# A change to a kernel

A Trainium2 kernel in raw Bass. Each change is traced through the code before it is run; then its result is given, and at the end why.

## The kernel

This version passes the check below. Parts that the changes do not touch are left out, as marked.

~~~python
from contextlib import ExitStack
import concourse.bass as bass
from concourse import mybir
P = 128
TQ = 4
QE = TQ * P
GQ = 4
GP = GQ // 2
CT = 4
CN = CT * P
HEADS = 8
RJ = 8
# ... lines 13 to 19 left out
I32 = mybir.dt.int32
AX_X = mybir.AxisListType.X
# ... lines 22 to 27 left out
def wait(eng, sem, value):
    if isinstance(value, int) and value <= 0:
        return
    if isinstance(sem, Signal):
        eng.wait_ge(sem.sem, value + sem.base)
    else:
        eng.wait_ge(sem, value)
def counts(done):
    return done.sem if isinstance(done, Signal) else done
class Signal:
    def __init__(self, sem, base):
        self.sem, self.base = sem, base
class Steps:
    def __init__(self, eng, sem, pin):
        self.eng, self.sem, self.n, self.pin = eng, sem, 0, pin
    def did(self, ins):
        ins.then_inc(self.sem, 1)
        self.n += 1
    def settle(self):
        self.eng.wait_ge(self.sem, self.n)
def gnn_kernel(nc, N, E, dims, a):
    F = dims["F"]
    NT, QT, ET = node_tiles(N), q_tiles(N), edge_tiles(E)
    NP, NPQ, EP = NT * P, QT * P, ET * P
    NQ, NG = ET // TQ, ET // TQ // GQ
    NC = -(-NT // CT)
    QC = -(-QT // CT)
# ... lines 55 to 57 left out
    KV, PAIR = 2 * F, 2 * F
    SC = F + HEADS
    AGG = SC + 1
    ACC = NP + QE
    KB = 8
    assert KB * CT * KV <= ACC
    assert RP <= P and F % 32 == 0 and AGG <= P
    def tiles_of(c, n=NT):
        return range(c * CT, min(n, (c + 1) * CT))
    def upper(c):
        return sum(len(tiles_of(m)) > 2 for m in range(c + 1))
    def valid(c):
        return min(N, (c + 1) * CN) - c * CN
    def ready(c):
        left = N - min(N, (c + 1) * CN)
# ... lines 73 to 78 stand in the diff
    with ctx:
        def sb(name, shape, dt=F32):
            return ctx.enter_context(nc.sbuf_tensor(name, shape, dt))
        def sem(name):
            return ctx.enter_context(nc.semaphore(name))
# ... lines 84 to 87 left out
        kv_table = dram("kv_table", (NP, KV))
        q_table = dram("q_table", (NPQ, F))
        pair_table = dram("pair_table", (NP, PAIR))
        ci_table = dram("ci_table", (NP, F))
        h_table = dram("h_table", (NP, F))
        rank_rows = dram("rank_rows", (NQ, QE), BF16)
        keep_rows = dram("keep_rows", (NQ, QE), BF16)
        deg_row = dram("deg_row", (NT, P))
        ident = sb("ident", [P, P])
        iota_s = sb("iota_s", [P, P])
        iota_col = sb("iota_col", [P, 1])
        ones = sb("ones", [P, P])
        x_nodes = sb("x_nodes", [P, NT, F])
# ... lines 101 to 104 left out
        starts = sb("starts", [1, ET], I32)
        offs = sb("offs", [1, ET], I32)
# ... lines 107 to 109 left out
        acc = sb("acc", [P, ACC])
        acc_max = sb("acc_max", [P, ACC])
        spare = sb("spare", [P, 2 * NP])
# ... lines 113 to 127 left out
        rows = sb("rows", [P, GQ, TQ, KV])
# ... lines 129 to 132 left out
        h_new = sb("h_new", [P, 2, CT, F])
        half = sb("half", [P, 2, CT, F])
        z_inv = sb("z_inv", [P, CT, HEADS])
        stats = sb("stats", [P, 2, CT, BN_DIM])
        moments = sb("moments", [P, 2, CT, 2])
        dev = sb("dev", [P, 2, CT])
        stats_2 = sb("stats_2", [P, 2, CT, BN_DIM])
        moments_2 = sb("moments_2", [P, 2, CT, 2])
        dev_2 = sb("dev_2", [P, 2, CT])
        eps = sb("eps", [P, 1])
        small = sb("small", [P, 2, 2, CT])
        r_all = sb("r_all", [P, NT])
        s_all = sb("s_all", [P, NT])
        degree = sb("degree", [P, 4, NT])
        deg_t = sb("deg_t", [NT, P])
        deg_in, r_deg, c_in, c_out = (degree[:, m, :] for m in range(4))
        bn_stat = sb("bn_stat", [F, 2, NC, BN_DIM])
# ... lines 150 to 152 left out
        at = 0
        def carve(words):
            nonlocal at
            at += words
            return first_only[:, at - words:at]
        attr = carve(GQ * QE)[0:F1].rearrange("f (k e) -> f k e", k=GQ)
        rank_row = carve(GQ * QE // 2).bitcast(BF16).rearrange("p (k e) -> p k e", k=GQ)
        q_win = carve(GQ * TQ * F).rearrange("p (k j w) -> p k j w", k=GQ, j=TQ)
        pick = carve(2 * QE).rearrange("p (k e) -> p k e", k=2)
        at = 0
        keep_row = carve(GQ * QE // 2)[0:F].bitcast(BF16).rearrange("f (k e) -> f k e", k=GQ)
        scanned = carve(2 * QE)[0:F].rearrange("f (k e) -> f k e", k=2)
        last = carve(2 * QE).rearrange("p (k j e) -> p k j e", k=2, j=TQ)
# ... lines 166 to 171 stand in the diff
        r_wide = spare[0:F, NP:2 * NP]
        xu = spare[:, 0:NT * 2 * F].rearrange("p (t w) -> p t w", t=NT)
        at = NP
        W = RJ * P
        prep = [spare[:, at + m * W:at + (m + 1) * W] for m in range(3)]
        assert at + 3 * W + ET + 2 * NQ <= 2 * NP
        QB = 4
        assert QB * CT * F <= 3 * W
        q_all = spare[:, at:at + QB * CT * F].rearrange("p (b t w) -> p b t w", b=QB, t=CT)
        edge_i = prep[0][0:RP].bitcast(I32)
        rank_b = prep[2][0:RP, 0:W // 2].bitcast(BF16)
        edge_2 = prep[0][0:RP].bitcast(I32)
        prev_i = prep[1][0:RP].bitcast(I32)
        keep_b = prep[2][0:RP, 0:W // 2].bitcast(BF16)
        first_b = spare[:, at + 3 * W:at + 3 * W + ET].bitcast(I32)
        quad_i = spare[:, at + 3 * W + ET:at + 3 * W + ET + 2 * NQ].bitcast(I32).rearrange("p (m q) -> p m q", m=2)
        kv_out = acc[:, 0:KB * CT * KV].rearrange("p (b t w) -> p b t w", b=KB, t=CT)
        x_two = acc_max[:, 0:2 * F].rearrange("p (k f) -> p k f", k=2)
        x_two_t = acc_max[0:F1, 2 * F:2 * F + 2 * P].rearrange("f (k e) -> f k e", k=2)
        x_plus = acc_max[:, 2 * F + 2 * P:4 * F + 2 * P].rearrange("p (k f) -> p k f", k=2)
        gathered = acc_max[:, 4 * F + 2 * P:4 * F + 2 * P + 2 * CT * F].rearrange("p (b t f) -> p b t f", b=2, t=CT)
        bank = [ctx.enter_context(nc.psum_tensor(f"bank{n}", [P, 512], F32)) for n in range(8)]
        iota = bank[7][:, 0:P]
        hist = bank[6][:, 0:NT]
# ... lines 196 to 199 left out
        def over(v, n):
            return v.rearrange("p (t o) -> p t o", o=1).to_broadcast([P, v.shape[-1], n])
        iota_over = iota.rearrange("p (o e) -> p o e", o=1).to_broadcast([P, TQ, P])
        iota_over_hi = bank[7][:, 0:NT].rearrange("p (o e) -> p o e", o=1).to_broadcast([P, TQ, NT])
# ... lines 204 to 208 left out
        s_kv, s_edges, s_first, s_cols, s_src, s_quads = (sem(f"s_{n}") for n in ("kv", "edges", "first", "cols", "src", "quads"))
# ... lines 210 to 217 left out
        rows_in = sems("rows_in", GQ)
        attr_in, rank_in, keep_in = sems("attr_in", GP), sems("rank_in", GP), sems("keep_in", GP)
        win_in = sems("win_in", GQ)
        pick_done, q_done = sem("pick_done"), sem("q_done")
        prod_step, prod_done, score_step, clip_done, exp_done, msg_done = (
            sem(n) for n in ("prod_step", "prod_done", "score_step", "clip_done", "exp_done", "msg_done"))
# ... lines 224 to 235 stand in the diff
        node_var, node_dev = sem("node_var"), sem("node_dev")
        a_var, c_var, d_var, e_var = (Signal(node_var, m * NC) for m in range(4))
        a_dev, c_dev, d_dev, e_dev = (Signal(node_dev, m * NC) for m in range(4))
        e_var_2, e_dev_2 = sem("e_var_2"), sem("e_dev_2")
# ... lines 240 to 247 left out
        c_leak, c_act, c_scale, c_table, c_outs = sem("c_leak"), sem("c_act"), sem("c_scale"), sem("c_table"), sems("c_outs", 2)
        u_x, u_turned, u_cols, u_mm, u_done = (sem(f"u_{n}") for n in ("x", "turned", "cols", "mm", "done"))
        d_mm, d_sum, d_scale, d_table, d_outs = sem("d_mm"), sem("d_sum"), sem("d_scale"), sem("d_table"), sems("d_outs", 2)
# ... lines 251 to 255 left out
        assert QC - QUERIES <= PREP - 8 and NC <= PREP - 2 and PREP % GQ == 0
# ... lines 257 to 259 left out
        def rolled(eng, body, parts):
            for lo, hi, _, kind in parts:
                for i in range(lo, hi):
                    body(i, kind)
        PLAIN = [(0, 1, False, True), (1, TAIL, True, True), (TAIL, NG, False, True)]
        FIRST = [(0, PREP // GQ, False, True), (PREP // GQ, TAIL, True, True), (TAIL, NG, False, True)]
        SIDE = NT // GQ
        WITH_SIDE = [(0, 1, False, True), (1, SIDE, True, True), (SIDE, SIDE + 1, False, True),
                     (SIDE + 1, TAIL, True, False), (TAIL, NG, False, False)]
        def side_tile(q, kind):
            return kind and (not isinstance(q, int) or q < NT)
# ... lines 271 to 284 left out
        def rows_of(t, c, lo, hi):
            n = len(tiles_of(c))
            return t.rearrange("(t p) w -> p t w", p=P)[:, c * CT:c * CT + n, lo:hi]
# ... lines 288 to 291 left out
        def load_attr(sp, g, h):
            sp.dma_start(attr[0:F, 2 * h:2 * h + 2, :], a["attr_cols"][:, bass.ds(g * (2 * QE), 2 * QE)]).then_inc(attr_in[h], 16)
        def load_rank(sp, g, h):
            sp.dma_start(rank_row[:, 2 * h:2 * h + 2, :], pair_row(rank_rows, g).to_broadcast([P, 2 * QE])).then_inc(rank_in[h], 16)
        def load_keep(sp, g, h):
            sp.dma_start(keep_row[:, 2 * h:2 * h + 2, :], pair_row(keep_rows, g).to_broadcast([F, 2 * QE])).then_inc(keep_in[h], 16)
# ... lines 298 to 310 left out
        def store_pair(sp, c):
            n = len(tiles_of(c))
            wait(sp, a_x, c + 1)
            sp.dma_start(rows_of(pair_table, c, 0, F), x_nodes[:, c * CT:c * CT + n, :]).then_inc(x_outs[c % 2], 16)
            wait(sp, a_relu, c + 1)
            sp.dma_start(rows_of(pair_table, c, F, PAIR), half[:, c % 2, 0:n, :]).then_inc(relu_outs[c % 2], 16)
        def store_h(sp, c):
            wait(sp, d_table, c + 1)
            sp.dma_start(rows_of(h_table, c, 0, F), half[:, c % 2, 0:len(tiles_of(c)), :]).then_inc(d_outs[c % 2], 16)
        def store_out(sp, c):
            wait(sp, e_table, c + 1)
            n = len(tiles_of(c))
            sp.dma_start(a["out"][:, c * CT:c * CT + n, :], half[:, c % 2, 0:n, :]).then_inc(e_outs[c % 2], 16)
        @block.sync
        def _(sp):
# ... lines 326 to 331 left out
            def load_between(c):
# ... lines 333 to 339 left out
                if c == 3:
                    sp.dma_start(first_b, a["tile_first"].to_broadcast([P, ET])).then_inc(s_cols, 16)
                if c == 4:
                    sp.dma_start(rank_col[:].bitcast(I32), a["dst_cols"]).then_inc(s_cols, 16)
                if c == 5:
                    sp.dma_start(quad_i[:, 0, :], a["quad_first"].to_broadcast([P, NQ])).then_inc(s_quads, 16)
                    sp.dma_start(quad_i[:, 1, :], a["quad_before"].to_broadcast([P, NQ])).then_inc(s_quads, 16)
                if c == 6:
                    wait(sp, ranked, 1)
                    sp.dma_start(by_row(rank_rows), rank_b).then_inc(rows_out, 16)
                    sp.dma_start(beta[:], a["L3_gnn_beta"].rearrange("(o f) -> o f", o=1).to_broadcast([P, F])).then_inc(s_beta, 16)
# ... lines 351 to 383 left out
            def first_pass(i, kind):
                for h in range(GP):
                    g = i * GP + h
                    if not (static(i) and i == NG - 1):
# ... lines 388 to 397 left out
                        if static(i) and 0 < g < PREP // 2:
                            for c in (2 * g - 2, 2 * g - 1):
                                if c < NC:
                                    here = slice(c * CT, c * CT + len(tiles_of(c)))
                                    sp.dma_start(x_nodes[:, here, :], a["x_nodes"][:, here, :]).then_inc(s_nodes, 16)
                        if static(i) and g == 1:
                            sp.dma_start(rank_last[:].bitcast(I32), a["dst_next"]).then_inc(s_next, 16)
# ... lines 405 to 426 left out
            sp.dma_start(r_wide, deg_row.rearrange("(o t) p -> o (t p)", o=1).to_broadcast([F, NP])).then_inc(deg_in_wide, 16)
            def second_pass(i, kind):
                for h in range(GP):
                    g = i * GP + h
                    if not (static(i) and i == NG - 1):
                        wait(sp, scan_done, g * 2 + 2)
                        load_keep(sp, g + GP, h)
            rolled(sp, second_pass, COUNTED)
            for c in range(NC):
# ... lines 436 to 454 stand in the diff
        @block.gpsimd
        def _(pool):
            pool.memset(ident[:], 0.0).then_inc(made, 1)
            pool.wait_ge(made, 1)
            pool.affine_select(out=ident[:], in_=ident[:], compare_op=ALU.not_equal, fill=1.0, base=0,
                               pattern=[[-1, P]], channel_multiplier=1).then_inc(made, 1)
            pool.iota(iota_s[:], [[1, P]], base=0, channel_multiplier=0, allow_small_or_imprecise_dtypes=True).then_inc(made_col, 1)
            pool.iota(iota_col[:], [[0, 1]], base=0, channel_multiplier=1, allow_small_or_imprecise_dtypes=True).then_inc(made_col, 1)
            pool.wait_ge(made_col, 2)
            for n, (tile, value) in enumerate(((x_cols[F:F1, 4 * CN:NPQ], 1.0), (msg[:, :, :, SC:AGG], 1.0), (acc[:, KB * CT * KV:ACC], 0.0), (x_turn[F:F1, :], 1.0))):
                wait(pool, ready_p, n)
                pool.memset(tile, value).then_inc(ready_p, 1)
            pool.wait_ge(ready_p, 4)
# ... lines 468 to 478 stand in the diff
                wait(pool, c_slope, c + 1)
# ... lines 480 to 489 stand in the diff
            for c in range(NC):
                for m, lo in enumerate((0, 1, 4, 7, 10)):
                    if c == lo:
                        pe.wait_ge(x_in[m], 16)
# ... lines 494 to 498 left out
                for m, t in enumerate(tiles_of(c)):
                    mm = pe.matmul(bank[2 * (c % 2) + m // 2][:, (m % 2) * KV:(m % 2 + 1) * KV], x_cols[:, t * P:(t + 1) * P],
                                   w_kv, start=True, stop=True)
                mm.then_inc(kv_mm, 1)
            pe.wait_ge(s_weights, 16)
            def queries(c):
                wait(pe, q_scaled, c - 1)
                for m, t in enumerate(tiles_of(c, QT)):
                    mm = pe.matmul(bank[5 + c % 2][:, m * F:(m + 1) * F], x_cols[:, t * P:(t + 1) * P], w_q, start=True, stop=True)
                mm.then_inc(q_mm, 1)
            for c in range(QUERIES):
                queries(c)
            pe.wait_ge(kv_act, NC)
            pe.wait_ge(kv_dve, upper(NC - 1))
# ... lines 513 to 524 left out
            def offsets(q):
                _, at = nc.values_load_multi_w_load_instructions(offs[0:1, bass.ds(q * TQ, TQ)], engines=[pe.engine],
                                                                 min_val=0, max_val=QE - P, skip_runtime_bounds_check_because=NODES)
                return at
            def window(out, nrow, at, left, right):
                for j in range(TQ):
                    here = bass.ds(at[j], P) if j else slice(0, P)
                    mm = pe.matmul(out[0:nrow, here], left(j), right(j), start=(j == 0), stop=(j == TQ - 1), skip_group_check=True)
                return mm
            s0 = passes[0]
            def factors(q, i, k, js):
                if 0 in js:
                    wait(pe, attr_in[k // 2], (i + 1) * 16)
                    wait(pe, msg_done, q - 1)
                    wait(pe, pick_done, q + 1)
                    wait(pe, win_in[k], (i + 1) * 16 * TQ)
                for j in js:
                    pe.matmul(quad(bank[k % 2], F)[:, j, :], attr[:, k, j * P:(j + 1) * P], w_e, start=True, stop=True)
                    mm = pe.matmul(quad(bank[2 + k % 2], F)[:, j, :], pick[:, k % 2, j * P:(j + 1) * P], q_win[:, k, j, :], start=True, stop=True)
                if TQ - 1 in js:
                    mm.then_inc(q_done, 1)
            def aggregate0(q, k):
                at = offsets(q)
                wait(pe, same0_ready, q + 1)
                wait(pe, msg_done, q + 1)
                wait(pe, s0.copied, q)
                window(bank[4], AGG, at, lambda j: msg[:, k % 2, j, :], lambda j: same[:, k % 2, j, :]).then_inc(s0.agg_done.sem, 1)
            same0_ready = s0.same_done
            def turn_sums(c):
                wait(pe, s0.copied, ready(c) + 1)
# ... lines 555 to 565 left out
            def pool_x(c):
                wait(pe, a_cols, c + 1)
                for m, t in enumerate(tiles_of(c)):
                    mm = pe.matmul(bank[6][:, m * F:(m + 1) * F], x_turn[:, t * P:(t + 1) * P], w_pool, start=True, stop=True)
                mm.then_inc(a_pool, 1)
# ... lines 571 to 573 left out
            def first_pass(i, kind):
                for k in range(GQ):
# ... lines 576 to 592 left out
                    if query(q) is not None:
# ... lines 594 to 602 left out
                    turn_sums(c)
                for c in ripe(slot, 2):
                    turn_x(c)
                    pool_x(c)
            pe.wait_ge(deg_done, 1)
# ... lines 608 to 614 stand in the diff
                tr.then_inc(turn_done, 1)
            def back(q, k):
                wait(pe, scan_done, q + 1)
                wait(pe, peak_done, q)
                for j in range(TQ):
                    tr = pe.transpose(quad(bank[3], F)[:, j, :], scanned[:, k % 2, j * P:(j + 1) * P], ident[0:F, 0:F])
                tr.then_inc(back_done, 1)
            def sums(q, k, at):
                wait(pe, s1.same_done, q + 1)
                wait(pe, s1.copied, q)
                window(bank[2], F, at, lambda j: rows[:, k, j, 0:F], lambda j: same[:, k % 2, j, :]).then_inc(s1.agg_done.sem, 1)
            def count(q, k):
                for _, n, half_of in count_of(q, k):
                    wait(pe, hot_done, n + 1)
                    for j in range(TQ):
                        mm = pe.matmul(hist, hot_lo[:, half_of, j, :], hot_hi[:, half_of, j, :], start=(static(n) and n == 0 and j == 0),
                                       stop=(static(n) and n == NQ - 1 and j == TQ - 1), skip_group_check=True)
                    mm.then_inc(hist_done, 1)
            def select(q, k, at):
# ... lines 634 to 636 left out
                window(bank[4], F, at, lambda j: peak[:, j, :], lambda j: last[:, k % 2, j, :]).then_inc(sel_done, 1)
# ... lines 638 to 644 left out
            def norm_second(c):
# ... lines 646 to 650 left out
                pe.matmul(out, w_n2, acc_max[0:F, here], start=False, stop=True).then_inc(b_mm, 1)
# ... lines 652 to 677 left out
            for c in range(NC):
                wait(pe, c_leak, c + 1)
                wait(pe, c_act, c - 3)
                for m, t in enumerate(tiles_of(c)):
                    tr = pe.transpose(bank[(0, 1, 5, 6)[c % 4]][:, m * F:(m + 1) * F], acc[0:F, t * P:(t + 1) * P], ident[0:F, 0:F])
                tr.then_inc(c_turned, 1)
# ... lines 684 to 692 stand in the diff
                for m, t in enumerate(tiles_of(c)):
                    mm = pe.matmul(pair_of_banks[c % 2][m // 2][:, (m % 2) * 2 * F:(m % 2 + 1) * 2 * F], acc[0:nrow, t * P:(t + 1) * P],
                                   rhs[:], start=True, stop=True)
# ... lines 696 to 701 stand in the diff
                    if side_tile(q, kind):
                        wait(pe, u_x, q + 1)
                        wait(pe, u_done, q)
                        pe.transpose(bank[3][0:F, 0:P], x_two[:, k % 2, :], ident[:]).then_inc(u_turned, 1)
                    if static(q):
                        for c in ripe(q, 1):
                            wait(pe, s2.copied, ready(c) + 1)
                            products(c, F, rhs_4, d_sum, d_mm)
                    spread(s2, q, i, k)
# ... lines 711 to 722 stand in the diff
                    if static(q):
                        for c in ripe(q, 1):
# ... lines 725 to 730 stand in the diff
                products(c, F1, rhs_5, e_sum, e_mm)
        @block.scalar
        def _(act):
            act.preload_act_table_set("natural_log_exp_and_others")
            for c in range(NC):
# ... lines 736 to 738 left out
                act.copy(kv_out[:, c % KB, 0:n, :], bank[2 * (c % 2)][:, 0:n * KV].rearrange("p (t w) -> p t w", t=n)).then_inc(kv_act, 1)
            def queries(c):
# ... lines 741 to 743 left out
                act.mul(q_all[:, c % QB, 0:n, :], bank[5 + c % 2][:, 0:n * F].rearrange("p (t w) -> p t w", t=n), float(D) ** -0.5).then_inc(q_scaled, 1)
# ... lines 745 to 758 left out
            def spread(q, k, dst, nrow, src, part, summed, held, copied):
# ... lines 760 to 762 left out
                act.mul(part[0:nrow, k % 2:k % 2 + 1], dst[0:nrow, bass.ds(first, 1)], cont[0:nrow, bass.ds(q, 1)]).then_inc(counts(held), 1)
                wait(act, summed, q + 1)
                act.copy(dst[0:nrow, bass.ds(first + 1, QE - 1)], src[0:nrow, 1:QE])
                wait(act, held, q + 1)
                act.activation(dst[0:nrow, bass.ds(first, 1)], src[0:nrow, 0:1], ACT.Identity,
                               bias=part[0:nrow, k % 2:k % 2 + 1]).then_inc(counts(copied), 1)
            s0 = passes[0]
# ... lines 770 to 810 left out
            def first_pass(i, kind):
                for k in range(GQ):
# ... lines 813 to 815 left out
                    wait(act, clip_done, q + 1)
                    wait(act, s0.agg_done, q - 1)
                    act.activation(weight_of[k % 2], score[:], ACT.Exp)
                    act.activation(msg[:, k % 2, :, F:SC], score[:], ACT.Exp).then_inc(exp_done, 1)
# ... lines 820 to 836 left out
            act.copy(deg_t[:], bank[5][0:NT, 0:P]).then_inc(deg_copied, 1)
            s1 = passes[1]
# ... lines 839 to 842 left out
            def keep_part(c, second):
                wait(act, b_mm, 2 * c + 1 + second)
                act.copy(chunk(acc_max if second else acc, c), bank[5][0:F, 0:len(tiles_of(c)) * P]).then_inc(b_copy, 1)
# ... lines 846 to 873 left out
            def shifted(c):
                act.activation(chunk(acc_max, c), chunk(acc_max, c), ACT.Identity, bias=bn_a[:, 6:7], scale=bn_a[:, 1:2]).then_inc(c_part, 1)
            def table3(c):
                wait(act, c_scale, c + 1)
                wait(act, c_outs[c % 2], c // 2 * 16)
# ... lines 879 to 892 left out
            s2 = passes[2]
            def tile_row(t, q):
                return t[:, bass.ds(q, 1), :].rearrange("p o f -> p (o f)")
            def nodes4(slot):
                for c in ripe(slot, 1):
                    root(c, d_var, d_dev)
                for c in ripe(slot, 2):
                    wait(act, d_scale, c + 1)
                    wait(act, d_outs[c % 2], c // 2 * 16)
# ... lines 902 to 924 left out
            s3 = passes[3]
# ... lines 926 to 951 left out
        def _(dve):
# ... lines 953 to 956 left out
            def edge_rows():
                dve.wait_ge(s_edges, 16)
                by_tile = edge_i.rearrange("p (j e) -> p j e", j=RJ)
                dve.tensor_tensor(rank_b.rearrange("p (j e) -> p j e", j=RJ), by_tile, by_tile[:, :, 0:1].to_broadcast([RP, RJ, P]),
                                  ALU.subtract).then_inc(ranked, 1)
            def edge_columns():
# ... lines 963 to 968 left out
                dve.tensor_tensor(offs[:].rearrange("o (q t) -> o q t", t=TQ), by_quad, by_quad[:, :, 0:1].to_broadcast([1, NQ, TQ]),
                                  ALU.subtract).then_inc(offs_done, 1)
                dve.tensor_tensor(cont[:], quad_i[:, 0, :], quad_i[:, 1, :], ALU.is_equal).then_inc(offs_done, 1)
            def constants():
# ... lines 973 to 981 left out
                dve.sem_inc(prep_done, 1)
            for c in range(NC):
                n = len(tiles_of(c))
                if n > 2:
                    wait(dve, kv_mm, c + 1)
                    wait(dve, kv_outs[c % KB], c // KB * 16)
                    dve.tensor_copy(kv_out[:, c % KB, 2:n, :], bank[2 * (c % 2) + 1][:, 0:(n - 2) * KV].rearrange("p (t w) -> p t w", t=n - 2)).then_inc(kv_dve, 1)
# ... lines 989 to 998 left out
            dve.wait_ge(kv_act, NC)
            dve.memset(bank[2][:, TQ * F:QE], 0.0)
            dve.memset(bank[4][:], 0.0).then_inc(ready_v, 1)
            def ends(step):
# ... lines 1003 to 1012 left out
                if step == 3:
# ... lines 1014 to 1016 left out
                    dve.tensor_tensor(keep_b, edge_2, prev_i, ALU.is_equal).then_inc(ranked, 1)
# ... lines 1018 to 1035 left out
            s0 = passes[0]
            def picks(q, i, k):
                wait(dve, rank_in[k // 2], (i + 1) * 16)
                wait(dve, q_done, q - 1)
                dve.tensor_scalar(pick[:, k % 2, :], rank_row[:, k, :], iota_col[:, 0:1], None, ALU.is_equal).then_inc(pick_done, 1)
# ... lines 1041 to 1050 left out
            def norm_of(c, root, r, s):
                n = len(tiles_of(c))
                wait(dve, root, c + 1)
                st.did(dve.reciprocal(r, dev[:, c % 2, 0:n]))
                st.settle()
                if s is not None:
                    st.did(dve.scalar_tensor_tensor(out=s, in0=moments[:, c % 2, 0:n, 0], scalar=-1.0, in1=r, op0=ALU.mult, op1=ALU.mult))
                    st.settle()
            def nodes1(c):
                n = len(tiles_of(c))
                here = slice(c * CT, c * CT + n)
                turned = bank[5][:, 0:n * AGG].rearrange("p (t w) -> p t w", t=n)
                if c == 0:
                    dve.wait_ge(s_nodes, 16 * NC)
                wait(dve, a_turned, c + 1)
                st.did(dve.tensor_scalar(z_inv[:, 0:n, :], turned[:, :, F:SC], 1e-6, None, ALU.add))
                dve.tensor_copy(deg_in[:, here], turned[:, :, SC])
                st.settle()
                st.did(dve.reciprocal(z_inv[:, 0:n, :], z_inv[:, 0:n, :]))
                st.settle()
                st.did(dve.tensor_tensor(heads(turned[:, :, 0:F]), heads(turned[:, :, 0:F]),
                                         z_inv[:, 0:n, :].rearrange("p t (h o) -> p t h o", o=1).to_broadcast([P, n, HEADS, D]), ALU.mult))
                wait(dve, a_x, c - 1)
                st.settle()
                st.did(dve.tensor_tensor(h_new[:, c % 2, 0:n, :], turned[:, :, 0:F], x_nodes[:, here, :], ALU.add))
                st.settle()
                dve.sem_inc(a_sum, 1)
                moments_of(c, [h_new[:, c % 2, m, :] for m in range(n)], a_var)
            def scale1(c):
                n = len(tiles_of(c))
                wait(dve, a_x, c - 1)
                norm_of(c, a_dev, small[:, c % 2, 0, 0:n], small[:, c % 2, 1, 0:n])
                dve.sem_inc(a_scale, 1)
            def first_pass(i, kind):
                for k in range(GQ):
# ... lines 1086 to 1092 stand in the diff
                    dve.tensor_tensor(prod[:], quad(bank[k % 2], F), prod[:], ALU.mult).then_inc(prod_done, 1)
                    wait(dve, prod_done, q + 1)
                    dve.tensor_reduce(score[:], heads(prod[:]), AX_X, ALU.add).then_inc(score_step, 1)
                    wait(dve, score_step, q + 1)
                    dve.tensor_scalar(score[:], score[:], 5.0, -5.0, ALU.min, ALU.max).then_inc(clip_done, 1)
                    wait(dve, s0.agg_done, q - 1)
                    one_hot(same[:, k % 2], iota_over, rank_col, q, P).then_inc(s0.same_done.sem, 1)
                    for c in ripe(q, 2):
                        scale1(c)
                    wait(dve, exp_done, q + 1)
                    dve.tensor_tensor(heads(msg[:, k % 2, :, 0:F]), heads(rows[:, k, :, F:KV]),
                                      weight_of[k % 2].rearrange("p j (h o) -> p j h o", o=1).to_broadcast([P, TQ, HEADS, D]),
                                      ALU.mult).then_inc(msg_done, 1)
# ... lines 1106 to 1114 left out
            picks(0, 0, 0)
# ... lines 1116 to 1121 left out
            st.did(dve.tensor_scalar(deg_in, deg_in, 1.0, None, ALU.max))
            st.settle()
            st.did(dve.reciprocal(r_deg, deg_in))
            st.settle()
            dve.sem_inc(deg_done, 1)
            dve.wait_ge(deg_root, 1)
            st.did(dve.reciprocal(c_in, c_in))
            st.settle()
            s1 = passes[1]
            def means(c):
                wait(dve, s1.copied, ready(c) + 1)
                wait(dve, deg_in_wide, 16)
                dve.tensor_tensor(chunk(acc, c), chunk(acc, c), chunk(r_wide, c), ALU.mult).then_inc(b_mean, 1)
            def node_stats(c):
                wait(dve, b_copy, 2 * c + 2)
                dve.bn_stats(bn_stat[:, 0, c, :], acc[0:F, c * CN:c * CN + valid(c)])
                dve.bn_stats(bn_stat[:, 1, c, :], acc_max[0:F, c * CN:c * CN + valid(c)]).then_inc(b_stat, 1)
            def hots(q, k):
                for of, n, half_of in count_of(q, k):
                    wait(dve, hist_done, n - 1)
                    one_hot(hot_lo[:, half_of], iota_over, src_lo, of, P)
                    one_hot(hot_hi[:, half_of], iota_over_hi, src_hi, of, NT).then_inc(hot_done, 1)
            def second_pass(i, kind):
                for k in range(GQ):
                    q = i * GQ + k
                    wait(dve, s1.agg_done, q - 1)
                    one_hot(same[:, k % 2], iota_over, rank_col, q, P).then_inc(s1.same_done.sem, 1)
# ... lines 1149 to 1155 left out
                    dve.tensor_tensor_scan(scanned[:, k % 2, :], keep_row[:, k, :], bank[k % 2][0:F, :],
                                           0.0 if static(q) and q == 0 else scanned[:, (k - 1) % 2, QE - 1:QE],
                                           ALU.mult, ALU.max).then_inc(scan_done, 1)
# ... lines 1159 to 1172 left out
            wait(dve, b_stat, NC)
# ... lines 1174 to 1178 left out
            st.settle()
            st.did(dve.tensor_tensor(bn_a[:, 0:2], bn_a[:, 0:2], bn_par[:, 0:2], ALU.mult))
            st.settle()
            st.did(dve.tensor_tensor(bn_a[:, 2:4], bn_mv[:, :, 0], bn_a[:, 0:2], ALU.mult))
            st.settle()
            st.did(dve.tensor_tensor(bn_a[:, 4:6], bn_par[:, 2:4], bn_a[:, 2:4], ALU.subtract))
            st.settle()
            dve.tensor_tensor(bn_a[:, 6:7], bn_a[:, 4:5], bn_a[:, 5:6], ALU.add).then_inc(bn_done, 1)
            dve.wait_ge(ci_root, 1)
            st.did(dve.reciprocal(c_out, c_out))
            st.settle()
            def scale3(c):
                n = len(tiles_of(c))
                here = slice(c * CT, c * CT + n)
                norm_of(c, c_dev, r_all[:, here], s_all[:, here])
                wait(dve, c_table, c - 1)
                dve.tensor_tensor(small[:, c % 2, 0, 0:n], r_all[:, here], c_out[:, here], ALU.mult)
                dve.tensor_tensor(small[:, c % 2, 1, 0:n], s_all[:, here], c_out[:, here], ALU.mult).then_inc(c_scale, 1)
            def both(c):
                wait(dve, c_part, c + 1)
                dve.scalar_tensor_tensor(out=chunk(acc, c), in0=chunk(acc, c), scalar=bn_a[:, 0:1], in1=chunk(acc_max, c),
                                         op0=ALU.mult, op1=ALU.add).then_inc(c_both, 1)
# ... lines 1201 to 1203 left out
            for c in range(NC):
                n = len(tiles_of(c))
                here = slice(c * CT, c * CT + n)
                if c + 2 < NC:
                    both(c + 2)
                wait(dve, c_turned, c + 1)
                st.did(dve.tensor_tensor(x_nodes[:, here, :], bank[(0, 1, 5, 6)[c % 4]][:, 0:n * F].rearrange("p (t w) -> p t w", t=n),
                                         x_nodes[:, here, :], ALU.add))
                st.settle()
                dve.sem_inc(c_act, 1)
                moments_of(c, [x_nodes[:, t, :] for t in tiles_of(c)], c_var)
                if c > 0:
# ... lines 1216 to 1221 stand in the diff
                tiles = tiles_of(c)
                wait(dve, u_done, NT)
                wait(dve, d_mm, c + 1)
                for m, t in enumerate(tiles):
                    b = (bank[0], bank[1], bank[5], bank[6])[2 * (c % 2) + m // 2][:, (m % 2) * 2 * F:(m % 2 + 1) * 2 * F]
                    ins = dve.scalar_tensor_tensor(out=xu[:, t, :], in0=b, scalar=c_in[:, t:t + 1], in1=xu[:, t, :], op0=ALU.mult, op1=ALU.add)
                st.did(ins)
                st.settle()
                dve.sem_inc(d_sum, 1)
                moments_of(c, [xu[:, t, 0:F] for t in tiles], d_var)
            def scale4(c):
                here = slice(c * CT, c * CT + len(tiles_of(c)))
                norm_of(c, d_dev, r_all[:, here], s_all[:, here])
                dve.sem_inc(d_scale, 1)
            def third_pass(i, kind):
                for k in range(GQ):
# ... lines 1238 to 1243 stand in the diff
                        for c in ripe(q, 1):
                            nodes4(c)
            rolled(dve, third_pass, PLAIN)
            for slot in (NQ, NQ + 1):
# ... lines 1248 to 1251 left out
            s3 = passes[3]
# ... lines 1253 to 1255 left out
            def nodes5(c):
                wait(dve, v_done, NT)
                wait(dve, e_mm, c + 1)
                moments_of(c, [b[:, 0:F] for b in centred(c)], e_var)
            def sum5(c):
                tiles = tiles_of(c)
                norm_of(c, e_dev, r_all[:, c * CT:c * CT + len(tiles)], None)
                wait(dve, e_table, c - 1)
                for m, t in enumerate(tiles):
                    ins = dve.scalar_tensor_tensor(out=h_new[:, c % 2, m, :], in0=centred(c)[m][:, F:2 * F], scalar=r_all[:, t:t + 1],
                                                   in1=x_nodes[:, t, :], op0=ALU.mult, op1=ALU.add)
                st.did(ins)
                st.settle()
                dve.sem_inc(e_sum, 1)
                for m in range(len(tiles)):
                    ins = dve.bn_stats(stats_2[:, c % 2, m, :], h_new[:, c % 2, m, :])
                st.did(ins)
                st.settle()
# ... lines 1274 to 1276 left out
            def scale5(c):
# ... lines 1278 to 1280 left out
                st.did(dve.reciprocal(small[:, c % 2, 0, 0:n], dev_2[:, c % 2, 0:n]))
                st.settle()
                dve.scalar_tensor_tensor(out=small[:, c % 2, 1, 0:n], in0=moments_2[:, c % 2, 0:n, 0], scalar=-1.0,
                                         in1=small[:, c % 2, 0, 0:n], op0=ALU.mult, op1=ALU.mult).then_inc(e_scale, 1)
# ... lines 1285 to 1291 left out
            def fourth_pass(i, kind):
                for k in range(GQ):
                    q = i * GQ + k
                    wait(dve, s3.agg_done, q - 1)
                    for j in range(TQ):
# ... lines 1297 to 1302 stand in the diff
                                                 scalar=r_all[:, bass.ds(q, 1)], in1=beta_row, op0=ALU.mult, op1=ALU.add).then_inc(v_plus, 1)
                    if static(q):
                        nodes5_at(q)
            dve.wait_ge(s_weight, 16)
# ... lines 1307 to 1314 left out
def laid_out(inputs):
    import numpy as np
    x = np.asarray(inputs["x"])
    src, dst = np.asarray(inputs["src"]), np.asarray(inputs["dst"])
    attr, weight = np.asarray(inputs["edge_attr_96"]), np.asarray(inputs["edge_weight"])
    n, f = x.shape
    e = src.shape[0]
    nt, qt, et = node_tiles(n), q_tiles(n), edge_tiles(e)
    def padded(v, rows, value):
        out = np.full((rows,) + v.shape[1:], value, v.dtype)
        out[:v.shape[0]] = v
        return out
    xp = padded(x, qt * P, 0)
    dp = padded(dst, et * P, n)
    before = np.full((et * P,), -1, dst.dtype)
    before[1:] = dp[:-1]
    after = np.full((et * P,), -1, dst.dtype)
    after[:-1] = dp[1:]
    tiles = dp.reshape(et, P)
    return n, e, f, {
        "x_nodes": np.ascontiguousarray(xp[:nt * P].reshape(nt, P, f).transpose(1, 0, 2)),
        "x_cols": np.ascontiguousarray(xp.T),
        "dst_tiles": tiles,
        "dst_before": before.reshape(et, P),
        "dst_cols": np.ascontiguousarray(tiles.T),
        "dst_next": np.ascontiguousarray(after.reshape(et, P).T),
# ... lines 1341 to 1346 stand in the diff
        "weights": np.concatenate([np.concatenate([np.asarray(inputs[w]), np.asarray(inputs[b])[None] if b else np.zeros((1, f), x.dtype)])
                                   for w, b in _MATRICES], axis=1),
        "columns": np.stack([np.asarray(inputs[name]) for name in _COLUMNS], axis=1),
        **{name: np.ascontiguousarray(inputs[name]) for name in _ROWS},
    }
def kernel(**inputs):
# ... lines 1353 to 1362 left out
    return got.transpose(1, 0, 2).reshape(nt * P, f)[:n]
~~~

## The check

Each version is built for the chip and then run in the instruction-level simulator with its race detector on. The run must end, and the outputs must be finite and agree with the reference within bounds. A version can fail by a data race, a semaphore race, a deadlock, NaN or inf, wrong values, a read of memory that it has not written, or a refusal by the build. The simulator fills memory that was never written with NaN and refuses most reads of bytes that still belong to an earlier tile. The race detector takes semaphore waits and drains, with what follows from them, as order. Queue order serves between TensorE's matmuls and transposes, except in the row-tile case below; on another engine it does not order a compute instruction's write after an earlier compute instruction's read, whatever the distance. It also counts as data races, when nothing orders them, two engines on one PSUM bank and 32-partition quadrant, reads included; two matmuls from different row tiles of one tiling mode into one bank and quadrant; and two Pool instructions in which different Q7 cores both read or both write the same 16 partitions, the cores being counted from each operand's start partition. A wait on an engine's compute instruction covers its earlier compute instructions. Most reads of SBUF or PSUM bytes last written under another tensor's name are refused, padding included.

## Change 1, to the kernel above

~~~diff
--- before.py
+++ after.py
@@ -73,6 +73,22 @@
         return -(-(E - left) // QE) - 1
     TAIL = ready(0) // GQ
     assert TAIL > 14
+    EVERY = 3
+    PARTS = 3
+    START = NC + 2 + EVERY
+    picked = list(range(START, TAIL * GQ, EVERY))
+    piece_of = [NT * m // EVERY for m in range(EVERY + 1)]
+    order_of = {q: g for g, q in enumerate(picked)}
+    def piece(q):
+        for m in range(EVERY):
+            g = order_of.get(q + EVERY - m)
+            if g is not None:
+                return g, m
+        return None
+    def gathers(n, q):
+        return TQ - 1 if n > 1 and q in order_of else TQ
+    def arrivals(n, q):
+        return 16 * sum(gathers(m, p) for m in range(n + 1) for p in range(q % GQ, q + 1 if m == n else NQ, GQ))
     def ripe(slot, lag):
         return [c for c in range(NC) if ready(c) + lag == slot]
     ctx = ExitStack()
@@ -166,6 +182,21 @@
         peak = carve(TQ * F).rearrange("p (j f) -> p j f", j=TQ)
         hot_lo = carve(QE).bitcast(BF16).rearrange("p (k j e) -> p k j e", k=2, j=TQ)
         hot_hi = carve(TQ * 64).bitcast(BF16).rearrange("p (k j e) -> p k j e", k=2, j=TQ)[:, :, :, 0:NT]
+        FREE = 4 * F + 2 * P + 2 * CT * F
+        TW = PARTS * F // 2
+        NEAR = (ACC - FREE) // (TW * CT) * CT
+        near = acc_max[:, FREE:FREE + NEAR * TW].bitcast(BF16).rearrange("p (t w) -> p t w", t=NEAR)
+        at = 0
+        far = carve((NT - NEAR) * TW).bitcast(BF16).rearrange("p (t w) -> p t w", t=NT - NEAR)
+        stage = carve(2 * CT * F).rearrange("p (b t f) -> p b t f", b=2, t=CT)
+        left = carve(CT * F).rearrange("p (t f) -> p t f", t=CT)
+        src_row = carve(2 * P).bitcast(I32).rearrange("p (b e) -> p b e", b=2)
+        away = carve(P)
+        hundreds = carve(NT)
+        found = spare[:, NT * 2 * F:NT * 2 * F + NT * P // 2].bitcast(BF16).rearrange("p (t e) -> p t e", t=NT)
+        assert NT * 2 * F + NT * P // 2 <= 2 * NP
+        def exact(t, n=1):
+            return near[:, t:t + n, :] if t < NEAR else far[:, t - NEAR:t - NEAR + n, :]
         weight_col = src_hi
         x_cols = acc_max[0:F1, 0:NPQ]
         x_turn = spare[0:F1, 0:NP]
@@ -224,12 +255,16 @@
         turn_done, scan_done, back_done, peak_done, last_done, sel_done, hot_done, hist_done = (
             sem(n) for n in ("turn_done", "scan_done", "back_done", "peak_done", "last_done", "sel_done", "hot_done", "hist_done"))
         max_held, max_copied = sem("max_held"), sem("max_copied")
+        stage_in, src_in = Signal(attr_in[0], 16 * NG), Signal(rank_in[0], 16 * NG)
+        staged, away_done, found_done, found_used, fetched = (
+            Signal(x, NQ) for x in (prod_step, score_step, clip_done, exp_done, prod_done))
         edge_sems = [sem(n) for n in ("same_done", "agg_done", "held", "copied")]
         class Pass:
             def __init__(self, n):
                 self.n = n
                 self.same_done, self.agg_done, self.held, self.copied = (Signal(x, n * NQ) for x in edge_sems)
-                self.rows = n * NG * 16 * TQ
+                self.n = n
+                self.picks = (n - 2) * len(picked)
         passes = [Pass(n) for n in range(4)]
         a_turned, a_sum, a_scale, a_x, a_turned_x, a_cols, a_pool, a_relu = (
             sem(f"a_{n}") for n in ("turned", "sum", "scale", "x", "turned_x", "cols", "pool", "relu"))
@@ -436,19 +471,36 @@
                 wait(sp, c_table, c + 1)
                 sp.dma_start(rows_of(ci_table, c, 0, F), half[:, c % 2, 0:len(tiles_of(c)), :]).then_inc(c_outs[c % 2], 16)
             sp.dma_start(weight_col[:], a["weight_cols"]).then_inc(s_weight, 16)
+            def load_stage(n, c):
+                wait(sp, staged, (n - 2) * NC + c - 1)
+                m = len(tiles_of(c))
+                sp.dma_start(stage[:, c % 2, 0:m, :], rows_of(ci_table if n == 2 else h_table, c, 0, F)).then_inc(stage_in.sem, 16)
+            def load_sources(n, g):
+                wait(sp, away_done, (n - 2) * len(picked) + g - 1)
+                t = picked[g] * TQ + TQ - 1
+                sp.dma_start(src_row[:, g % 2, :], a["src_rows"][t:t + 1, :].to_broadcast([P, P])).then_inc(src_in.sem, 16)
+            def load_table(n, outs):
+                for b in range(2):
+                    wait(sp, outs[b], 16 * len(range(b, NC, 2)))
+                for c in range(NC):
+                    load_stage(n, c)
+                for g in range(len(picked)):
+                    load_sources(n, g)
+            load_table(2, c_outs)
             for slot in range(NQ + 2):
                 for c in ripe(slot, 2):
                     store_h(sp, c)
+            load_table(3, d_outs)
             for slot in range(NQ + 3):
                 for c in ripe(slot, 3):
                     store_out(sp, c)
             for b in range(2):
                 wait(sp, e_outs[b], 16 * len(range(b, NC, 2)))
-        def edge_pass_pool(pool, table, width, freed):
+        def edge_pass_pool(pool, n, table, width, freed):
             for q in range(NQ):
                 k = q % GQ
                 wait(pool, freed, q - GQ + 1)
-                for j in range(TQ):
+                for j in range(gathers(n, q)):
                     t = q * TQ + j
                     pool.indirect_dma_start(rows[:, k, j, 0:width], None, table,
                                             bass.IndirectOffsetOnAxis(ap=src_idx[:, t:t + 1], axis=0)).then_inc(rows_in[k], 16)
@@ -468,11 +520,11 @@
             pool.wait_ge(s_src, 16)
             for b in range(KB):
                 wait(pool, kv_outs[b], 16 * len(range(b, NC, KB)))
-            edge_pass_pool(pool, kv_table, KV, msg_done)
+            edge_pass_pool(pool, 0, kv_table, KV, msg_done)
             for b in range(2):
                 wait(pool, x_outs[b], 16 * len(range(b, NC, 2)))
                 wait(pool, relu_outs[b], 16 * len(range(b, NC, 2)))
-            edge_pass_pool(pool, pair_table, PAIR, passes[1].agg_done)
+            edge_pass_pool(pool, 1, pair_table, PAIR, passes[1].agg_done)
             for c in range(NC):
                 wait(pool, c_both, c + 1)
                 pool.tensor_scalar(chunk(acc_max, c), chunk(acc, c), 0.0, -0.99, ALU.min, ALU.mult).then_inc(c_slope, 1)
@@ -480,10 +532,10 @@
                 pool.tensor_tensor(chunk(acc, c), chunk(acc, c), chunk(acc_max, c), ALU.add).then_inc(c_leak, 1)
             for b in range(2):
                 wait(pool, c_outs[b], 16 * len(range(b, NC, 2)))
-            edge_pass_pool(pool, ci_table, F, passes[2].agg_done)
+            edge_pass_pool(pool, 2, ci_table, F, passes[2].agg_done)
             for b in range(2):
                 wait(pool, d_outs[b], 16 * len(range(b, NC, 2)))
-            edge_pass_pool(pool, h_table, F, passes[3].agg_done)
+            edge_pass_pool(pool, 3, h_table, F, passes[3].agg_done)
         @block.tensor
         def _(pe):
             pe.wait_ge(s_kv, 16)
@@ -608,7 +660,7 @@
             pe.transpose(bank[5][0:NT, 0:P], r_deg, ident[:]).then_inc(deg_turned, 1)
             s1 = passes[1]
             def turn_rows(q, i, k):
-                wait(pe, rows_in[k], s1.rows + (i + 1) * 16 * TQ)
+                wait(pe, rows_in[k], arrivals(1, q))
                 wait(pe, scan_done, q - 1)
                 for j in range(TQ):
                     tr = pe.transpose(bank[k % 2][0:F, j * P:(j + 1) * P], rows[:, k, j, F:PAIR], ident[:])
@@ -684,9 +736,21 @@
             def spread(s, q, i, k):
                 at = offsets(q)
                 wait(pe, s.same_done, q + 1)
-                wait(pe, rows_in[k], s.rows + (i + 1) * 16 * TQ)
+                wait(pe, rows_in[k], arrivals(s.n, q))
+                if q in order_of:
+                    wait(pe, fetched, s.picks + order_of[q] + 1)
                 wait(pe, s.copied, q - 1)
                 window(bank[2 + 2 * (k % 2)], F, at, lambda j: rows[:, k, j, 0:F], lambda j: same[:, k % 2, j, :]).then_inc(s.agg_done.sem, 1)
+            def fetch(s, q):
+                at = piece(q)
+                if at is None:
+                    return
+                g, m = at
+                wait(pe, found_done, (s.picks + g) * EVERY + m + 1)
+                for t in range(piece_of[m], piece_of[m + 1]):
+                    mm = pe.matmul(bank[0][:, 0:PARTS * F], found[:, t, :], exact(t)[:, 0, :], start=(t == 0), stop=(t == NT - 1),
+                                   skip_group_check=True)
+                mm.then_inc(found_used.sem, 1)
             pair_of_banks = ((bank[0], bank[1]), (bank[5], bank[6]))
             def products(c, nrow, rhs, freed, done):
                 wait(pe, freed, c - 1)
@@ -696,6 +760,7 @@
                 mm.then_inc(done, 1)
             s2 = passes[2]
             pe.wait_ge(ones_row, 1)
+            wait(pe, c_act, NC)
             def third_pass(i, kind):
                 for k in range(GQ):
                     q = i * GQ + k
@@ -711,12 +776,14 @@
                     if side_tile(q, kind):
                         wait(pe, u_cols, q + 1)
                         pe.matmul(bank[3][:, P:P + 2 * F], x_two_t[:, k % 2, :], rhs_u[:], start=True, stop=True).then_inc(u_mm, 1)
+                    fetch(s2, q)
             rolled(pe, third_pass, WITH_SIDE)
             for c in ripe(NQ, 1):
                 wait(pe, s2.copied, ready(c) + 1)
                 products(c, F, rhs_4, d_sum, d_mm)
             s3 = passes[3]
             pe.wait_ge(ones_row, 2)
+            wait(pe, d_sum, NC)
             def fourth_pass(i, kind):
                 for k in range(GQ):
                     q = i * GQ + k
@@ -725,6 +792,7 @@
                             wait(pe, s3.copied, ready(c) + 1)
                             products(c, F1, rhs_5, e_sum, e_mm)
                     spread(s3, q, i, k)
+                    fetch(s3, q)
             rolled(pe, fourth_pass, PLAIN)
             for c in ripe(NQ, 1):
                 wait(pe, s3.copied, ready(c) + 1)
@@ -1086,7 +1154,7 @@
                     q = i * GQ + k
                     if not (static(q) and q == NQ - 1):
                         picks(q + 1, i if k < GQ - 1 else i + 1, (k + 1) % GQ)
-                    wait(dve, rows_in[k], s0.rows + (i + 1) * 16 * TQ)
+                    wait(dve, rows_in[k], arrivals(0, q))
                     wait(dve, q_done, q + 1)
                     dve.tensor_tensor(prod[:], quad(bank[2 + k % 2], F), rows[:, k, :, 0:F], ALU.mult).then_inc(prod_step, 1)
                     wait(dve, prod_step, q + 1)
@@ -1216,6 +1284,41 @@
                     scale3(c - 1)
             scale3(NC - 1)
             s2 = passes[2]
+            def make_exact(s, c):
+                n = len(tiles_of(c))
+                x = stage[:, c % 2, 0:n, :]
+                part = [exact(c * CT, n)[:, :, m * F:(m + 1) * F] for m in range(PARTS)]
+                wait(dve, stage_in, ((s.n - 2) * NC + c + 1) * 16)
+                st.did(dve.tensor_copy(part[0], x))
+                st.settle()
+                st.did(dve.tensor_tensor(left[:, 0:n, :], x, part[0], ALU.subtract))
+                st.settle()
+                dve.sem_inc(staged.sem, 1)
+                st.did(dve.tensor_copy(part[1], left[:, 0:n, :]))
+                st.settle()
+                st.did(dve.tensor_tensor(part[2], left[:, 0:n, :], part[1], ALU.subtract))
+                st.settle()
+            def find(s, q):
+                at = piece(q)
+                if at is None:
+                    return
+                g, m = at
+                if m == 0:
+                    wait(dve, src_in, (s.picks + g + 1) * 16)
+                    st.did(dve.tensor_scalar(away, src_row[:, g % 2, :], iota_col[:, 0:1], None, ALU.subtract))
+                    st.settle()
+                    dve.sem_inc(away_done.sem, 1)
+                lo, hi = piece_of[m], piece_of[m + 1]
+                wait(dve, found_used, (s.picks + g - 1) * EVERY + m + 1)
+                dve.tensor_tensor(found[:, lo:hi, :], away.rearrange("p (o e) -> p o e", o=1).to_broadcast([P, hi - lo, P]),
+                                  over(hundreds[:, lo:hi], P), ALU.is_equal).then_inc(found_done.sem, 1)
+            def take(s, q, k):
+                n = s.picks + order_of[q]
+                wait(dve, found_used, (n + 1) * EVERY)
+                dve.tensor_reduce(rows[:, k, TQ - 1, 0:F], bank[0][:, 0:PARTS * F].rearrange("p (m f) -> p f m", m=PARTS), AX_X,
+                                  ALU.add).then_inc(fetched.sem, 1)
+            st.did(dve.tensor_scalar(hundreds, iota_s[:, 0:NT], float(P), None, ALU.mult))
+            st.settle()
             dve.memset(x_two_t[F:F1, :, :], 1.0).then_inc(ones_row, 1)
             dve.memset(acc[F:F1, 0:NP], 1.0).then_inc(ones_row, 1)
             def nodes4(c):
@@ -1238,6 +1341,11 @@
                     q = i * GQ + k
                     wait(dve, s2.agg_done, q - 1)
                     one_hot(same[:, k % 2], iota_over, rank_col, q, P).then_inc(s2.same_done.sem, 1)
+                    if q in order_of:
+                        take(s2, q, k)
+                    if 0 < q <= NC:
+                        make_exact(s2, q - 1)
+                    find(s2, q)
                     if static(q):
                         for c in ripe(q, 2):
                             scale4(c)
@@ -1297,6 +1405,11 @@
                         at = bass.ds(q * TQ + j, 1)
                         ins = dve.tensor_scalar(same[:, k % 2, j, :], iota_s[:], rank_col[:, at], weight_col[:, at], ALU.is_equal, ALU.mult)
                     ins.then_inc(s3.same_done.sem, 1)
+                    if q in order_of:
+                        take(s3, q, k)
+                    if 0 < q <= NC:
+                        make_exact(s3, q - 1)
+                    find(s3, q)
                     if side_tile(q, kind):
                         wait(dve, v_done, q - 1)
                         dve.scalar_tensor_tensor(out=x_plus[:, k % 2, :], in0=xu[:, bass.ds(q, 1), 0:F].rearrange("p o f -> p (o f)"),
@@ -1341,6 +1454,7 @@
         "tile_first": np.ascontiguousarray(tiles[:, 0]).reshape(1, et),
         "quad_first": np.ascontiguousarray(tiles[::TQ, 0]).reshape(1, et // TQ),
         "quad_before": np.ascontiguousarray(before.reshape(et, P)[::TQ, 0]).reshape(1, et // TQ),
+        "src_rows": padded(src, et * P, n).reshape(et, P),
         "src_cols": np.ascontiguousarray(padded(src, et * P, n).reshape(et, P).T),
         "weight_cols": np.ascontiguousarray(padded(weight, et * P, 0).reshape(et, P).T),
         "attr_cols": np.ascontiguousarray(padded(attr, et * P, 0).T),
~~~

### Trace

1. Hunks in order.
 - Constants: EVERY=3, PARTS=3, START=NC+5, `picked`, `piece`, `gathers`, `arrivals`.
 - Views: `near` in acc_max, `far`, `stage`, `left`, `src_row`, `away`, `hundreds` in first_only, `found` in spare.
 - Semaphores: `stage_in` on attr_in[0], `src_in` on rank_in[0], five Signals on pass-0 semaphores. `Pass.rows` becomes `picks`.
 - SP: `load_stage`, `load_sources`, `load_table`, called for passes 2 and 3.
 - Pool: `edge_pass_pool` skips the fourth gather for picked quads.
 - PE: waits use `arrivals`; `fetch` writes bank[0] columns 0:3F; waits on c_act and d_sum are added.
 - DVE: `make_exact`, `find`, `take`, `hundreds`.
 - Host: `src_rows`.

2. Do the gather counts still match? For pass 2, `arrivals(2, q)` adds 16*4 for every quad of slot k in passes 0 and 1, then 64 or 48 for each quad of slot k up to q. Pool issues `range(gathers(n, q))` under the same rule. With q=START, the last term is 48, as issued. A later batch in one slot waits `freed, q - GQ + 1`, so its increments cannot fill the wait for q. The rows semaphores close.

3. Are the borrowed bases right? `load_attr` and `load_rank` are one DMA per half per group, and the pass-0 waits `(i + 1) * 16` end at 16*NG. prod_step, score_step, clip_done, prod_done and exp_done each rise once per quad, to NQ. The bases agree.

4. Does the space fit? `F % 32 == 0` and `edge_attr_96` fit F=96; `KB * CT * KV <= ACC` then needs NT at least 44. With NT=47 as an example, NP=6016, FREE=384+256+768=1408, TW=144, NEAR=5120//576*4=32, so near ends at 1408+4608=6016, inside 6528. found ends at 47*192+47*64=12032, which equals 2*NP. The width of first_only is left out, so that sum cannot be formed.

5. Do `near` and bank[0] meet older users? near starts after `gathered`. Older chunks of acc_max are finished by c_leak, c_turned and c_act, through which DVE has gone. PE reaches bank[0] after `wait(pe, c_act, NC)`; in pass 3 after `wait(pe, d_sum, NC)`. Picks lie below TAIL*GQ <= ready(0), while `products` starts at ready(0)+1. Closed.

6. Run the fetch with NC=12: START=17. `piece(14)` gives (0,0), `piece(15)` (0,1), `piece(16)` (0,2). `make_exact` runs at q=1..12, so all tables exist before find at 14. At q=17 DVE takes g=0 after `found_used` reaches 3, then finds g=1, m=0. PE's fetch for g=1 waits on found_done 4, a DVE instruction after that take, so bank[0] is not restarted while being read. Piece bounds cover 0..NT, start only at t=0, stop at NT-1.

7. Can `away` be overwritten under its last reader? In the same example, at q=17 `find` writes away for g=1. The last reader was found_done 3; `take` waited found_used 3, which PE raises after waiting for found_done 3. Closed. `found` pieces wait on found_used of the previous pick. `rows[:, k, 3]` is written after `s2.agg_done, q - 1`, past the reader q-4, and PE waits on `fetched`.

8. Are the values right? away = src - p and hundreds = 128t, so equality marks node 128t+p. Three bf16 parts carry the fp32 value through successive remainders, and the reduce adds them in fp32. The products with ones are exact. The bf16 operands are legal for TensorE, and the reduce has one PSUM input.

9. Which DMAs can be in flight on stage_in? `wait(sp, staged, (n - 2) * NC + c - 1)`: for n=2, c=0 the value is -1, for c=1 it is 0, and `if isinstance(value, int) and value <= 0: return` drops both. SP issues stage DMA 0 and DMA 1 back to back, each `.then_inc(stage_in.sem, 16)` on the one attr_in[0]. The only gates before them, on c_outs, precede both.

10. What does the reader wait for? `make_exact(s2, 0)` at q=1: `wait(dve, stage_in, ((s.n - 2) * NC + c + 1) * 16)`, that is base+16. Total possible from DMA 0 and DMA 1 before DVE has staged anything is 32. The Trainium skill's DMA page says that completion is not FIFO per issuing engine and that two DMAs in flight on one semaphore can satisfy a wait before the earlier one has landed; it asks for one semaphore per in-flight slot. So base+16 can be met by parts of both or by DMA 1 alone.

11. Does something else order DMA 1 after DMA 0? The destinations are different halves of `stage`, and SP executes no wait between. Middle trip c=5: SP waits for staged 4, meaning chunks 0..3 are consumed; DMA 4 may still be in flight with DMA 5, while DVE waits base+80 for chunk 4. Last trip c=NC-1 is alike with chunk NC-2. Nothing closes it.

12. Do the printed older streams do this? `x_outs[c % 2]`, `kv_outs[c % KB]`, `attr_in[h]` and `rows_in[k]` each have a semaphore per slot, and s_nodes is waited for at its full 16*NC. The new stage has two slots and one semaphore, which differs.

13. Is src_in the same? `load_sources` waits `away_done ... + g - 1`: for g=0 and 1 in pass 2 it is skipped, so both DMAs add to rank_in[0], and find for g=0 waits base+16. This is the same fault, met later at the first `find`.

14. Can SP deadlock? Its source loads for pass 2 need away_done from finds below TAIL*GQ, and `store_h` is needed only at tail slots. Pass 3 tables wait for d_outs, already stored. No cycle is found.

15. Ranking. The arithmetic, banks and counts close. The first fault is the stage_in wait at pass 2, q=1, which increments of stage DMA 0 and DMA 1 can both meet on every schedule's ordering relation; src_in repeats it. A stale read of stage would be its consequence, but the wait itself is met first. The forecast is a semaphore race.

Verdict before the run: it fails with a semaphore race (chance of passing: 8 in 100).

### Result

The version failed with a semaphore race.

~~~text
SemaphoreRace: DVE (I-85963) waits for semaphore $157 attr_in0 >= 848, which can be met by SP (I-7007) (incremented it to 848) and also by SP (I-7008) (incremented it to 864): on hardware the wait may pass after either.
~~~

## Trying a fix

Steps 9 to 11 found this fault: `attr_in0` >= 848 is `stage_in` with base 832 (`NG` = 52) plus 16, and I-7007 and I-7008 are stage DMAs 0 and 1. Step 13's `src_in` repeats it. Each parity slot needs its own semaphore and its own count.

~~~diff
--- before.py
+++ after.py
@@ -256,5 +256,5 @@
             sem(n) for n in ("turn_done", "scan_done", "back_done", "peak_done", "last_done", "sel_done", "hot_done", "hist_done"))
         max_held, max_copied = sem("max_held"), sem("max_copied")
-        stage_in, src_in = Signal(attr_in[0], 16 * NG), Signal(rank_in[0], 16 * NG)
+        stage_in, src_in = ([Signal(x, 16 * NG) for x in pair] for pair in (attr_in, rank_in))
         staged, away_done, found_done, found_used, fetched = (
             Signal(x, NQ) for x in (prod_step, score_step, clip_done, exp_done, prod_done))
@@ -475,9 +475,9 @@
                 wait(sp, staged, (n - 2) * NC + c - 1)
                 m = len(tiles_of(c))
-                sp.dma_start(stage[:, c % 2, 0:m, :], rows_of(ci_table if n == 2 else h_table, c, 0, F)).then_inc(stage_in.sem, 16)
+                sp.dma_start(stage[:, c % 2, 0:m, :], rows_of(ci_table if n == 2 else h_table, c, 0, F)).then_inc(stage_in[c % 2].sem, 16)
             def load_sources(n, g):
                 wait(sp, away_done, (n - 2) * len(picked) + g - 1)
                 t = picked[g] * TQ + TQ - 1
-                sp.dma_start(src_row[:, g % 2, :], a["src_rows"][t:t + 1, :].to_broadcast([P, P])).then_inc(src_in.sem, 16)
+                sp.dma_start(src_row[:, g % 2, :], a["src_rows"][t:t + 1, :].to_broadcast([P, P])).then_inc(src_in[g % 2].sem, 16)
             def load_table(n, outs):
                 for b in range(2):
@@ -1289,5 +1289,5 @@
                 x = stage[:, c % 2, 0:n, :]
                 part = [exact(c * CT, n)[:, :, m * F:(m + 1) * F] for m in range(PARTS)]
-                wait(dve, stage_in, ((s.n - 2) * NC + c + 1) * 16)
+                wait(dve, stage_in[c % 2], ((s.n - 2) * len(range(c % 2, NC, 2)) + c // 2 + 1) * 16)
                 st.did(dve.tensor_copy(part[0], x))
                 st.settle()
@@ -1305,5 +1305,5 @@
                 g, m = at
                 if m == 0:
-                    wait(dve, src_in, (s.picks + g + 1) * 16)
+                    wait(dve, src_in[g % 2], ((s.n - 2) * len(range(g % 2, len(picked), 2)) + g // 2 + 1) * 16)
                     st.did(dve.tensor_scalar(away, src_row[:, g % 2, :], iota_col[:, 0:1], None, ALU.subtract))
                     st.settle()
~~~

On one slot, stage DMA c+2 follows `staged` c+1, which DVE raises after its wait for chunk c; `away_done` does the same for the source rows. Between passes, `d_outs` orders the streams. Both semaphores of each pair end pass 0 at 16*`NG`, so the bases hold, and the parity counts carry over for odd totals. No space is added. The remaining risk is a later fault in the fetch or in left-out uses of `first_only` and `acc_max`. Chance of passing: 77 in 100.

The patched version passed the check.

The run confirms that the patched version passes the whole check; it was not run on a chip. The patch cures the fault. It keeps both slots of `stage` and `src_row` and both loads in flight, and gives up nothing of the change. The `src_in` half answers the same slip, which no message named and no run tested alone. That `d_outs` orders the two passes rests partly on left-out ACT lines, and that both semaphores of each pair end pass 0 at 16*`NG` rests partly on left-out SP lines.

## Why change 1 failed

The deciding rule is the check's semaphore rule. When a wait is what shows that a DMA load has landed, another load's increment that the wait does not count is safe only when it is ordered after the wait, or after the increments that the wait counted. Here the second load was ordered after neither.

Before the change, `attr_in` and `rank_in` had one semaphore for each half, so each wait counted the loads of its own half.

A chip could be harmed too. The Trainium skill's DMA page says that completion is not FIFO per issuing engine, and reports stale data when two DMAs in flight share a semaphore. `tensor_copy(part[0], x)` could then read `stage` before its data lands. That was not run.

The trace in hindsight. The forecast of a semaphore race was right, and steps 9 to 11 decided it. Step 13 named the same slip in `src_in` on `rank_in[0]`, which the message does not report; the patched version mends both. Steps 4 and 6 use example sizes (NT=47, NC=12), and step 4 leaves the `first_only` sum open because its width is left out. For the checker, the later pass settles the doubts on space, bank[0], counts and deadlock.

To carry over. When a change adds a double-buffered DMA load, put numbers into its gate for the first trips and check whether two loads can be in flight on one semaphore while the reader waits for a partial total. If so, give each slot its own semaphore and its own count, hold the later load back until the reader's wait has passed or the earlier load has landed, or let the reader wait for the total of all the loads in flight.
